# A change to a kernel

A Trainium2 kernel in raw Bass. Each change is traced through the code before it is run; then its result is given, and at the end why.

## The inputs

The reference program's inputs, by name, type and shape:

~~~text
r_item_emb_d128: float32 [2048, 128]
r_item_id: int32 [2048]
r_likes_level: int32 [2048]
r_views_level: int32 [2048]
r_item_seq: int32 [2048, 50]
L0_rec_item_table: float32 [91718, 128]
L0_rec_cate_table: float32 [11, 128]
L0_rec_mm_w: float32 [128, 128]
L0_rec_mm_b: float32 [128]
L0_rec_mm_ln_g: float32 [128]
L0_rec_mm_ln_b: float32 [128]
L0_rec_aw1: float32 [512, 64]
L0_rec_ab1: float32 [64]
L0_rec_aw2: float32 [64, 1]
L0_rec_ab2: float32 [1]
L0_rec_se_w1: float32 [5, 2]
L0_rec_se_b1: float32 [2]
L0_rec_se_w2: float32 [2, 5]
L0_rec_se_b2: float32 [5]
L0_rec_bil_W: float32 [4, 128, 128]
L0_rec_cross_K: float32 [2, 1920, 1920]
L0_rec_cross_bias: float32 [2, 1920]
L0_rec_w1: float32 [1920, 512]
L0_rec_b1: float32 [512]
L0_rec_ln1g: float32 [512]
L0_rec_ln1b: float32 [512]
L0_rec_w2: float32 [512, 256]
L0_rec_b2: float32 [256]
L0_rec_ln2g: float32 [256]
L0_rec_ln2b: float32 [256]
L0_rec_w3: float32 [256, 1]
L0_rec_b3: float32 [1]
~~~

## The kernel

This version passes the check below. Parts that the changes do not touch are left out, as marked.

~~~python
from contextlib import ExitStack
import concourse.bass as bass
from concourse import mybir
ALU = mybir.AluOpType
ACT = mybir.ActivationFunctionType
AX = mybir.AxisListType
F32 = mybir.dt.float32
F32R = mybir.dt.float32r
I32 = mybir.dt.int32
P = 128
EMB = 128
SEQ = 50
HID = 64
FIELDS = 5
FEATS = FIELDS + FIELDS * (FIELDS - 1) // 2
TILES = (4, 4, 4, 4)
# ... lines 17 to 20 left out
GRP = 10
SUB = 5
NG = SEQ // GRP
# ... lines 24 to 30 left out
SBUFS = 3
BANKS = 3
# ... lines 33 to 35 left out
DMA = 16
# ... lines 37 to 47 left out
for _name, _n in (("g1", 4), ("lb1", 4), ("g2", 2), ("lb2", 2), ("w3", 2 * TPC * TPC), ("cb", 2 * FEATS), ("ab1t", 1), ("aw2h", 2)):
# ... lines 49 to 51 left out
BLOCKS = 2 * FEATS * UNITS
STREAM = BLOCKS + FEATS
STEPS = 2 * FEATS
EARLY = 2
EXTRA = FEATS * UNITS
LEAD = 3
OPEN_TILES = 3
OPEN_STEPS = LEAD + NG * OPEN_TILES
EARLY_AT = OPEN_STEPS
# ... lines 61 to 69 stand in the diff
class Step:
# ... lines 71 to 81 stand in the diff
    plan[-1].last = True
    for k in range(FEATS):
        plan.append(Step(0, k, (0, EARLY), k * UNITS))
        plan[-1].early = True
    for c in range(CHUNKS):
# ... lines 87 to 92 stand in the diff
    where = group_steps()
# ... lines 94 to 112 stand in the diff
def link(eng, sem, ins):
    ins.then_inc(sem, 1)
    eng.wait_ge(sem, 1).then_inc(sem, -1)
def build(nc, idx_d, table_d, cate_d, embT_d, rows_d, cols_d, mmw_d, aw1_d, bil_d, kx_d, w1_d, w2_d, out_d, ntiles):
    assert sum(TILES) == ntiles
    with ExitStack() as ctx:
# ... lines 119 to 122 left out
        def sem(name):
            return ctx.enter_context(nc.semaphore(name))
        dnn_d = nc.dram_tensor("dnn_scratch", (ntiles, P, FEATS, P), F32, kind="Internal").ap()
        img_d = nc.dram_tensor("img_scratch", (ntiles, P, EMB), F32, kind="Internal").ap()
        xps = ps("xps", [P, BANKS + 1, 512])
        FCB = BANKS
# ... lines 129 to 135 stand in the diff
        spare = xps[:, 0:2, :].rearrange("p k n -> p (k n)")
        tps2 = spare[:, 0:SUB * P]
        gps2 = spare[:, SUB * P:(SUB + 1) * P]
        hscore2 = xps[:, 2, 0:GRP]
        x_at = -(-nc.sbuf_base // 32) * 32
        x1f = sb("x1f", [P, TPC, FEATS, P])
        x0f = sb("x0f", [P, TPC, FEATS, P])
        assert nc.sbuf_base == x_at + 8 * TPC * FEATS * P
        X1l = nc.alloc_sbuf_tensor_at("X1l", [P, TPC, FEATS, P], F32R, offset=x_at)
        X0l = nc.alloc_sbuf_tensor_at("X0l", [P, TPC, FEATS, P], F32R, offset=x_at + 4 * TPC * FEATS * P)
        X0h = sb("X0h", [P, TPC, FEATS, P], F32R)
        X1h = sb("X1h", [P, TPC, FEATS, P], F32R)
# ... lines 148 to 153 left out
        eT = sb("eT", [P, 2, SUB * P])
# ... lines 155 to 158 left out
        tT = sb("tT", [P, 2, P])
# ... lines 160 to 169 left out
        cb = tiny[:, 0:2]
# ... lines 171 to 183 left out
        tgt = sb("tgt", [P, EMB])
# ... lines 185 to 199 left out
        ident = sb("ident", [P, P])
# ... lines 201 to 216 left out
        def col(name, k, n=1):
            a, _ = COLS[name]
            return cols[:, a + k:a + k + n]
# ... lines 220 to 232 left out
        img_landed = [sem(f"img_landed{i}") for i in range(SBUFS)]
        act_done = sem("act_done")
# ... lines 235 to 242 left out
        x_ready = sem("x_ready")
        x0_free = sem("x0_free")
        bank_free = sem("bank_free")
# ... lines 246 to 250 left out
        feat_landed = [sem(f"feat_landed{i}") for i in range(SBUFS)]
        e_landed = [sem(f"e_landed{i}") for i in range(NG)]
        S_free = sem("S_free")
        tp_ready = sem("tp_ready")
        tp_free = sem("tp_free")
        tp2_ready = sem("tp2_ready")
        tp2_free = sem("tp2_free")
        eT_ready = sem("eT_ready")
        eT_free = sem("eT_free")
# ... lines 260 to 263 left out
        weighed = sem("weighed")
        e_free = sem("e_free")
        sum_done = sem("sum_done")
# ... lines 267 to 272 stand in the diff
        m_ready = sem("m_ready")
        fvar_ready = sem("fvar_ready")
        fsd_ready = sem("fsd_ready")
        tgt_ready = sem("tgt_ready")
        tT_ready = sem("tT_ready")
# ... lines 278 to 292 left out
        plan = make_plan()
        opening, early = plan[:EARLY_AT], plan[EARLY_AT:CHUNK_AT]
# ... lines 295 to 306 left out
        def by_tile(x, tiles):
            return x.rearrange("p (t b) -> p t b", b=P)[:, tiles[0]:tiles[1], :]
        def some(x, p):
            return x[:, p.tiles[0]:p.tiles[1], p.n, :]
        def fresh(p):
            return some((x1f, x0f)[p.layer], p)
        def e_sub(g, u, s):
            return e[:, g * GRP + 2 * s + u, :]
        block = ctx.enter_context(nc.Block())
        @block.sync
        def _(sp):
            sp.dma_start(idx_all[:], idx_d).then_inc(idx_in, DMA)
            sp.dma_start(dn[:].rearrange("p f b -> p (f b)"), embT_d).then_inc(img_in, DMA)
            sp.dma_start(mmw, mmw_d).then_inc(img_in, DMA)
            sp.dma_start(img_rows.rearrange("p q n -> p (q n)"), rows_d[:, 0:IMG_ROWS]).then_inc(img_in, DMA)
            sp.dma_start(rows[:], rows_d[:, IMG_ROWS:NROWS]).then_inc(consts_in, DMA)
            sp.dma_start(cols[:], cols_d).then_inc(consts_in, DMA)
            sp.dma_start(aw1, aw1_d.rearrange("(q p) n -> p q n", p=P)).then_inc(consts_in, DMA)
            sp.dma_start(bil[:], bil_d.rearrange("i d e -> d i e")).then_inc(late_in, DMA)
            sp.dma_start(w2[:], w2_d.rearrange("(k p) n -> p k n", p=P)).then_inc(late_in, DMA)
            for w in range(TOTAL):
# ... lines 328 to 331 left out
                sp.dma_start(raw[:, raw_slot(w), 0:width(w)], src).then_inc(raw_landed[raw_slot(w)], DMA)
            sp.wait_ge(out_stored, CHUNKS * DMA)
        @block.gpsimd
        def _(pool):
            nc.gpsimd.memset(ident[:], 0.0).then_inc(ident_z, 1)
# ... lines 337 to 339 left out
            pool.wait_ge(idx_in, DMA)
            def gather(dst, table, t, s, landed):
# ... lines 342 to 344 left out
                ).then_inc(landed, DMA)
# ... lines 346 to 352 left out
            for t in range(ntiles):
                for g in range(NG):
# ... lines 355 to 358 left out
                    for s in range(g * GRP, (g + 1) * GRP):
                        gather(e[:, s, :], table_d, t, s, e_landed[g])
                        if (s + 1) % (GRP if t < OPEN_TILES else SUB) == 0:
                            pool.wait_ge(e_landed[g], (t * GRP + s + 1 - g * GRP) * DMA)
        @block.tensor
        def _(pe):
            mm = nc.tensor.matmul
            def images():
                pe.wait_ge(img_in, 3 * DMA)
# ... lines 368 to 379 stand in the diff
                for s in range(SUB):
                    last = nc.tensor.transpose(tps2[:, s * P:(s + 1) * P], e_sub(g, 1, s), ident[:])
                if swing:
# ... lines 383 to 388 stand in the diff
                nc.tensor.transpose(gps, tgt[:], ident[:]).then_inc(tp_ready, 1)
            def hidden(shared=True):
                pe.wait_ge(te_ready, 1).then_inc(te_ready, -1)
                for a, b in ((0, 512), (512, SUB * P)):
                    if a and shared:
                        pe.wait_ge(hscore_free, 1).then_inc(hscore_free, -1)
                    for u in range(2):
                        last = mm(hsum[u * HID:(u + 1) * HID, a:b], A12[:], eT[:, u, a:b], start=True, stop=False)
                    if b == SUB * P:
                        last.then_inc(eT_free, 2)
                    for u in range(2):
                        last = mm(hsum[u * HID:(u + 1) * HID, a:b], A3[:], teT[:, u, a:b], start=False, stop=True)
                last.then_inc(h_ready, 1)
            def score(to=hscore):
                pe.wait_ge(hid_ready, 1).then_inc(hid_ready, -1)
                for s in range(SUB):
                    last = mm(to[:, 2 * s:2 * s + 2], hidT[:, s * P:(s + 1) * P], col("aw2h", 0, 2), start=True, stop=True)
                last.then_inc(score_ready, 1)
            def head_share(t):
                par = t % 2
                pe.wait_ge(tT_ready, 1).then_inc(tT_ready, -1)
                pe.wait_ge(bank4_free, 1).then_inc(bank4_free, -1)
                mm(mps[:, P:2 * P], A02[:], tT[:, par, :], start=True, stop=True)
                mm(mps[:, 2 * P:2 * P + 1], tT[:, par, :], avec[:], start=True, stop=True).then_inc(m_ready, 1)
# ... lines 413 to 418 left out
            def tail_turn(t):
                pe.wait_ge(se_ready, 1).then_inc(se_ready, -1)
                pe.wait_ge(tp_free, 1).then_inc(tp_free, -1)
                for f in range(FIELDS):
                    last = nc.tensor.transpose(tps[:, f * P:(f + 1) * P], S[:, t % SBUFS, f, :], ident[:])
                last.then_inc(tp_ready, 1)
            def tail_bilinear():
                pe.wait_ge(seT_ready, 1).then_inc(seT_ready, -1)
                pe.wait_ge(bank4_free, 1).then_inc(bank4_free, -1)
                for i in range(4):
                    last = mm(mps[:, i * P:(i + 1) * P], bil[:, i, :], dn[:, i, :], start=True, stop=True)
                last.then_inc(m_ready, 1)
# ... lines 431 to 438 stand in the diff
                pe.wait_ge(w_ready, 1).then_inc(w_ready, -1)
                for i in range(KG):
                    k = kg * KG + i
                    if p.n == 0:
                        pe.wait_ge(x_ready, 1).then_inc(x_ready, -1)
# ... lines 444 to 446 left out
                    m2 = mm(out, wl, Xh[:, a:b, k, :], start=False, stop=(k == FEATS - 1))
                    if i == 0:
                        m0.then_inc(split_free, 1)
                        if p.chunk and p.k == 0 and kg == 0:
# ... lines 451 to 455 left out
            def w1_products(c):
                T = TILES[c]
                assert T > 1
                tiles = [b for b in (0, 1, 3, 2) if b < T]
                whole = FEATS - LOOK if c == CHUNKS - 1 else FEATS
                order = [(k, b) for k in range(whole) for b in tiles] + [(k, b) for b in range(T) for k in range(whole, FEATS)]
                for k, b in order:
                    if b == 0:
                        pe.wait_ge(w_ready, 1).then_inc(w_ready, -1)
                        pe.wait_ge(x_ready, 1).then_inc(x_ready, -1)
                    if k == 0 and b < BANKS:
                        pe.wait_ge(bank_free, 1).then_inc(bank_free, -1)
# ... lines 468 to 486 left out
                for b in range(T, BANKS):
                    pe.wait_ge(bank_free, 1).then_inc(bank_free, -1)
# ... lines 489 to 511 left out
            def fc_w3(T):
                pe.wait_ge(bank4_free, 1).then_inc(bank4_free, -1)
                for js in pairs(T):
                    pe.wait_ge(g_ready, 1).then_inc(g_ready, -1)
                    for j in js:
                        for k in range(H2 // P):
                            last = mm(mps[0:T, 0:P], col("w3", (k * TPC + j) * TPC, T), g2T([j], k)[:, 0, :],
                                      start=(j == 0 and k == 0), stop=(j == T - 1 and k == H2 // P - 1))
                last.then_inc(logits_ready, 1)
            def opening_step(p):
                if p.summed:
                    pe.wait_ge(hscore_free, 1).then_inc(hscore_free, -1)
                    score(hscore2)
                if p.open:
                    hidden(shared=p.last)
                if p.pair is not None:
                    tail_bilinear()
                if p.lift is not None:
# ... lines 530 to 542 stand in the diff
                T, k = p.fc, p.k
                products(p, 0)
                if T and 2 <= k < T + 2:
                    fc_turn1(k - 2)
                if p.open:
                    hidden()
                if p.pair is not None:
                    tail_bilinear()
                if p.grp:
# ... lines 552 to 558 stand in the diff
                    fc_turn2(pairs(T)[0])
                if T > 2 and k == T + 4:
                    fc_turn2(pairs(T)[1])
                if T and k == T + 5:
                    fc_w3(T)
                products(p, 2)
                if T and 2 <= k < T + 2:
# ... lines 566 to 572 stand in the diff
            images()
            pe.wait_ge(ident_ok, 1)
            pe.wait_ge(consts_ok, 1)
            for p in opening:
                if p.lift == 0:
# ... lines 578 to 587 stand in the diff
                if j < T:
                    fc_turn1(j, j)
                if j:
                    fc_w2(j - 1, j - 1)
            for q, js in enumerate(pairs(T)):
# ... lines 593 to 595 left out
        def _(act):
            af = nc.scalar.activation
            def done(ins):
                link(act, act_done, ins)
            def images():
                act.wait_ge(img_var, 1).then_inc(img_var, -1)
                af(img_sd, img_mv[:, :, 1], ACT.Sqrt, bias=eps[:]).then_inc(img_sd_ready, 1)
                act.wait_ge(img_norm, 1).then_inc(img_norm, -1)
                flat = dn[:].rearrange("p t n -> p (t n)")
                af(flat, flat, ACT.Gelu).then_inc(img_gelu, 1)
                act.wait_ge(img_gelu, 1).then_inc(img_gelu, -1)
                act.dma_start(img_d.rearrange("t p n -> p t n"), dn[:]).then_inc(img_stored, DMA)
                act.wait_ge(img_stored, DMA)
# ... lines 609 to 620 stand in the diff
                if swing is not None:
                    af(tT[:, swing % 2, :], gps2, ACT.Copy).then_inc(tT_ready, 1)
                done(af(eT[:, 1, :], tps2, ACT.Copy))
                act.sem_inc(tp2_free, 1)
                act.sem_inc(eT_ready, 1)
            def copy_tT(t):
                act.wait_ge(tp_ready, 1).then_inc(tp_ready, -1)
                done(af(tT[:, t % 2, :], gps, ACT.Copy))
                act.sem_inc(tp_free, 1)
                act.sem_inc(tT_ready, 1)
            def exps(g):
                act.wait_ge(sc_ready, 1).then_inc(sc_ready, -1)
                if g:
                    af(corr[:, g:g + 1], nmax[:, g - 1:g], ACT.Exp, scale=-1.0, bias=nmax[:, g:g + 1])
                done(af(pw[:], sc[:, g, :], ACT.Exp, bias=nmax[:, g:g + 1], accum_out=gsum[:, g:g + 1]))
                act.sem_inc(p_ready, 1)
            def weigh(g):
                for s in range(GRP):
                    x = e[:, g * GRP + s, :]
                    last = af(x, x, ACT.Copy, scale=pw[:, s:s + 1])
                last.then_inc(weighed, 1)
            def tail_gate():
                act.wait_ge(gate_ready, 1).then_inc(gate_ready, -1)
                af(g5[:], g5[:], ACT.Exp, scale=-1.0).then_inc(gexp_ready, 1)
            def tail_copy(t, opened=False):
                if 0 < t <= TILES[0]:
                    act.wait_ge(dn_free, 1).then_inc(dn_free, -1)
                elif t:
                    act.wait_ge(dnn_stored, DMA * (t - TILES[0]))
# ... lines 650 to 653 left out
                else:
                    act.wait_ge(tp_ready, 1).then_inc(tp_ready, -1)
                    done(af(dn[:, 0:FIELDS, :].rearrange("p s b -> p (s b)"), tps, ACT.Copy))
                    act.sem_inc(tp_free, 1)
                act.sem_inc(S_free, 1)
                act.sem_inc(seT_ready, 1)
            def tail_store(t):
                act.wait_ge(dn_full, 1).then_inc(dn_full, -1)
                act.dma_start(dnn_d[t], dn[:, 0:FEATS, :]).then_inc(dnn_stored, DMA)
            def tail_hi(j):
                act.wait_ge(dn_full, 1).then_inc(dn_full, -1)
                af(X0h[:, j, :, :], dn[:, 0:FEATS, :], ACT.Copy).then_inc(hi_done, 1)
            def w_hi(w):
                rs, n = raw_slot(w), width(w)
                act.wait_ge(raw_landed[rs], DMA).then_inc(raw_landed[rs], -DMA)
                if w >= LOOK:
                    act.wait_ge(split_free, 1).then_inc(split_free, -1)
                af(Wh[:, split_slot(w), 0:n], raw[:, rs, 0:n], ACT.Copy).then_inc(hi_done, 1)
            def rows_load(c):
                act.wait_ge(x1_free, 1).then_inc(x1_free, -1)
                act.wait_ge(dnn_stored, DMA * (BASE[c] + TILES[c] - TILES[0]))
                for i, (a, b) in enumerate(LOADS):
                    act.dma_start(x1f[:, 0:TILES[c], a:b, :],
                                  dnn_d[BASE[c]:BASE[c] + TILES[c], :, a:b, :].rearrange("t p f b -> p t f b")).then_inc(rows_landed[i], DMA)
            def r_hi(c, k):
                for i, (a, _) in enumerate(LOADS):
                    if k == a:
                        act.wait_ge(rows_landed[i], c * DMA)
                act.wait_ge(x0_free, 1).then_inc(x0_free, -1)
                T = TILES[c]
                af(X0h[:, 0:T, k, :], x1f[:, 0:T, k, :], ACT.Copy).then_inc(hi_done, 1)
            def x_hi(p):
                act.wait_ge(xnew_ready, 1).then_inc(xnew_ready, -1)
                af(some((X1h, X0h)[p.layer], p), fresh(p), ACT.Copy).then_inc(xhi_done, 1)
            def fc_sd(T):
                act.wait_ge(fvar_ready, 1).then_inc(fvar_ready, -1)
                af(fsd[:, 0:T], fmv[:, 0:T, 1], ACT.Sqrt, bias=eps[:]).then_inc(fsd_ready, 1)
# ... lines 691 to 708 left out
            def fc_exp(c):
                T = TILES[c]
                act.wait_ge(logits_ready, 1).then_inc(logits_ready, -1)
                if c:
                    act.wait_ge(out_stored, c * DMA)
# ... lines 714 to 716 left out
            def fc_out(c):
                act.wait_ge(probs_ready, 1).then_inc(probs_ready, -1)
                act.dma_start(out_d[BASE[c]:BASE[c] + TILES[c], :], probs[0:TILES[c], :]).then_inc(out_stored, DMA)
            def load_table(func):
                done(af(warm, eps[:], func))
            def unit(w):
                if w + LOOK < TOTAL:
                    w_hi(w + LOOK)
            def opening_step(p):
                if p.fetch is not None:
                    head_fetch(p.fetch)
                if p.lift is not None:
                    tail_copy(p.lift, opened=True)
# ... lines 730 to 736 stand in the diff
                    copy_tT(p.swing)
                if p.gate is not None:
                    tail_gate()
                if p.summed:
                    exps(p.summed[1])
# ... lines 742 to 747 stand in the diff
                    r_hi(c, FEATS - 1)
                if T and k == T + 6:
                    fc_exp(c - 1)
                if T and k == T + 7:
                    fc_out(c - 1)
                if p.pair is not None:
                    tail_copy(p.pair)
                unit(p.first)
                if p.fetch is not None:
                    head_fetch(p.fetch)
                if p.summed:
                    exps(p.summed[1])
                    weigh(p.summed[1])
                if p.prev:
                    x_hi(p.prev)
                if p.gate is not None:
                    tail_gate()
                if p.grp:
                    copy_eT(0)
                unit(p.first + 1)
# ... lines 768 to 774 stand in the diff
                    fc_gelu2(pairs(T)[0])
# ... lines 776 to 785 stand in the diff
                for k in range(FEATS):
                    unit(EXTRA + c * STREAM + BLOCKS + k)
                    if k == 0:
                        x_hi(chunks[c][-1])
# ... lines 790 to 794 left out
            act.sem_inc(S_free, SBUFS)
            act.sem_inc(tp_free, 1)
            act.sem_inc(tp2_free, 1)
            act.sem_inc(eT_free, 2)
            act.wait_ge(consts_ok, 1).then_inc(consts_ok, -1)
            images()
            for p in opening:
                opening_step(p)
                if p.k == 6:
# ... lines 804 to 813 stand in the diff
            fc_sd(T)
            load_table(ACT.Gelu)
            for j in range(T):
# ... lines 817 to 820 left out
            for q, js in enumerate(pairs(T)):
# ... lines 822 to 826 left out
        def _(dve):
# ... lines 828 to 850 left out
            def head_aim(t):
                par, b = t % 2, t % SBUFS
                dve.wait_ge(img_landed[b], (t // SBUFS + 1) * DMA)
                dve.wait_ge(feat_landed[b], (t // SBUFS + 1) * (3 * DMA))
                done(v.tensor_tensor(tgt[:], S[:, b, 2, :], S[:, b, 3, :], ALU.add))
                dve.sem_inc(tgt_ready, 1)
                done(v.tensor_scalar(keep[:, par, :], idx_all[:, t, 0:SEQ], 0.0, None, ALU.not_equal))
                done(v.tensor_scalar(mbias[:, par, :], idx_all[:, t, 0:SEQ], 0.0, MASKED, ALU.is_equal, ALU.mult))
            def head_neg(t):
                par = t % 2
                dve.wait_ge(m_ready, 1).then_inc(m_ready, -1)
                done(v.tensor_scalar(negT[:, par, :], mps[:, P:2 * P], col("ab1t", 0), -1.0, ALU.add, ALU.mult))
                done(v.tensor_scalar(cb[:, par:par + 1], mps[:, 2 * P:2 * P + 1], aconst[:], None, ALU.add))
                dve.sem_inc(bank4_free, 1)
            def times_target(t):
                par = t % 2
                dve.wait_ge(eT_ready, 2).then_inc(eT_ready, -2)
                v.tensor_tensor(teT[:].rearrange("p u (s b) -> p (u s) b", b=P), eT[:].rearrange("p u (s b) -> p (u s) b", b=P),
                                tT[:, par:par + 1, :].to_broadcast([P, GRP, P]), ALU.mult).then_inc(te_ready, 1)
            def hidden_max(t):
                par = t % 2
                dve.wait_ge(h_ready, 1).then_inc(h_ready, -1)
                v.tensor_tensor(hidT[:].rearrange("p (s b) -> p s b", s=SUB), hsum.rearrange("p (s b) -> p s b", s=SUB),
                                negT[:, par:par + 1, :].to_broadcast([P, SUB, P]), ALU.max).then_inc(hid_ready, 1)
            def softmax_max(t, g, scores=hscore):
                par = t % 2
                k = slice(g * GRP, (g + 1) * GRP)
                dve.wait_ge(score_ready, 1).then_inc(score_ready, -1)
                done(v.scalar_tensor_tensor(out=sc[:, g, :], in0=scores, scalar=cb[:, par:par + 1], in1=keep[:, par, k],
                                            op0=ALU.add, op1=ALU.mult))
                dve.sem_inc(hscore_free, 1)
                done(v.tensor_tensor(sc[:, g, :], sc[:, g, :], mbias[:, par, k], ALU.add))
                done(v.tensor_reduce(gmax[:], sc[:, g, :], AX.X, ALU.max))
                before = nmax[:, g - 1:g] if g else -LEAST
                v.tensor_scalar(nmax[:, g:g + 1], gmax[:], -1.0, before, ALU.mult, ALU.min).then_inc(sc_ready, 1)
# ... lines 886 to 894 left out
            def history(t, g):
                par = t % 2
                softmax_sum(g)
                dve.wait_ge(weighed, 1).then_inc(weighed, -1)
                x = e[:, g * GRP:(g + 1) * GRP, :].rearrange("p s d -> p d s")
                done(v.tensor_reduce(hist[:] if g else acc[:, par, :], x, AX.X, ALU.add))
                dve.sem_inc(e_free, 1)
                if g:
                    done(v.scalar_tensor_tensor(out=acc[:, par, :], in0=acc[:, par, :], scalar=corr[:, g:g + 1],
                                                in1=hist[:], op0=ALU.mult, op1=ALU.add))
            def tail_fold(t):
# ... lines 906 to 921 left out
            def tail_gate_apply(t):
                b = t % SBUFS
                dve.wait_ge(gexp_ready, 1).then_inc(gexp_ready, -1)
                done(v.tensor_scalar(g5[:], g5[:], 1.0, None, ALU.add))
                done(v.reciprocal(g5[:], g5[:]))
                done(v.tensor_tensor(S[:, b, :, :], S[:, b, :, :],
                                     g5[:].rearrange("p (f o) -> p f o", o=1).to_broadcast([P, FIELDS, EMB]), ALU.mult))
                dve.sem_inc(se_ready, 1)
            def tail_pairs():
                dve.wait_ge(m_ready, 1).then_inc(m_ready, -1)
                at = FIELDS
                for i in range(4):
                    n = FIELDS - 1 - i
                    v.tensor_tensor(dn[:, at:at + n, :], dn[:, i + 1:FIELDS, :],
                                    mps[:, i * P:(i + 1) * P].rearrange("p (o b) -> p o b", o=1).to_broadcast([P, n, P]),
                                    ALU.mult).then_inc(dve_done, 1)
                    at += n
                dve.wait_ge(dve_done, 4).then_inc(dve_done, -4)
                dve.sem_inc(bank4_free, 1)
                dve.sem_inc(dn_full, 1)
            def tail_lo(j):
                dve.wait_ge(hi_done, 1).then_inc(hi_done, -1)
                hi = X0h[:, j, :, :].bitcast(F32)
                done(v.tensor_tensor(X0l[:, j, :, :], dn[:, 0:FEATS, :], hi, ALU.subtract))
                dve.sem_inc(dn_free, 1)
# ... lines 947 to 954 left out
            def r_lo(c, k):
                T = TILES[c]
                dve.wait_ge(hi_done, 1).then_inc(hi_done, -1)
                v.tensor_tensor(X0l[:, 0:T, k, :], x1f[:, 0:T, k, :], X0h[:, 0:T, k, :].bitcast(F32),
                                ALU.subtract).then_inc(x_ready, 1)
            def x_sum(p):
                v.tensor_tensor(fresh(p), some(X0h, p).bitcast(F32), some(X0l, p).bitcast(F32), ALU.add).then_inc(sum_done, 1)
# ... lines 962 to 968 stand in the diff
                dve.sem_inc(bank_free, 1)
                if p.layer == 1:
                    done(v.tensor_tensor(fresh(p), fresh(p), some(X1h, p).bitcast(F32), ALU.add))
                    done(v.tensor_tensor(fresh(p), fresh(p), some(X1l, p).bitcast(F32), ALU.add))
                dve.sem_inc(xnew_ready, 1)
                if p.k == STEPS - 1 and p.chunk + 1 < CHUNKS:
                    dve.sem_inc(x1_free, 1)
            def x_lo(p):
                Xh, Xl = ((X1h, X1l), (X0h, X0l))[p.layer]
                dve.wait_ge(xhi_done, 1).then_inc(xhi_done, -1)
                low = v.tensor_tensor(some(Xl, p), fresh(p), some(Xh, p).bitcast(F32), ALU.subtract)
                if not p.early:
                    low.then_inc(x_ready, 1)
            def unit(w):
                if w + LOOK < TOTAL:
                    w_lo(w + LOOK)
            def unit_out(w):
                if w + LOOK < TOTAL:
                    w_out()
# ... lines 988 to 1015 left out
            def h1_bias(b):
                done(v.tensor_tensor(h1[:, b, :], xps[:, b, :], row("b1"), ALU.add))
                dve.sem_inc(bank_free if b < BANKS else bank4_free, 1)
            def h1_rest(c):
# ... lines 1020 to 1022 left out
                if TILES[c] < BANKS:
                    dve.sem_inc(bank_free, BANKS - TILES[c])
            def opening_step(p):
# ... lines 1026 to 1029 left out
                if p.open:
                    hidden_max(p.open[0])
                if p.grp:
                    times_target(p.grp[0])
                if p.pair is not None:
                    tail_pairs()
                if p.gate is not None:
                    tail_gate_apply(p.gate)
                if p.summed:
                    history(*p.summed)
                if p.fold is not None:
                    tail_fold(p.fold)
                if p.aim is not None:
# ... lines 1043 to 1048 stand in the diff
                if c and k == 0:
                    r_lo(c, FEATS - 1)
                if prev:
                    x_sum(prev)
                if p.summed:
                    softmax_max(*p.summed)
                if T and k == 0:
                    h1_rest(c - 1)
                unit(p.first)
                if prev:
                    x_scale(prev)
                unit_out(p.first)
                if T and 3 <= k < T + 3:
                    fc_bias2(k - 3)
                if p.neg is not None:
                    head_neg(p.neg)
                if prev:
                    x_end(prev)
# ... lines 1067 to 1069 left out
                if p.open:
                    hidden_max(p.open[0])
                if p.summed:
                    history(*p.summed)
                unit(p.first + 1)
# ... lines 1075 to 1094 stand in the diff
                    head_aim(p.aim)
                if T and k == 0:
                    for j in range(T):
# ... lines 1098 to 1105 left out
            def w1_stage(c):
                for k in range(FEATS):
                    if k == 0:
                        x_sum(chunks[c][-1])
                        x_scale(chunks[c][-1])
                        x_end(chunks[c][-1])
                    if k == FEATS - 1 and c + 1 < CHUNKS:
                        dve.wait_ge(mm_done, 1).then_inc(mm_done, -1)
                        h1_bias(0)
                    unit(EXTRA + c * STREAM + BLOCKS + k)
                    unit_out(EXTRA + c * STREAM + BLOCKS + k)
                    if k == 0:
                        x_lo(chunks[c][-1])
# ... lines 1119 to 1125 stand in the diff
            dve.wait_ge(consts_in, (NCONST - 1) * DMA)
            done(v.tensor_tensor(A02[:, 0:HID], aw1[:, 0, :], aw1[:, 2, :], ALU.add))
            done(v.tensor_copy(A02[:, HID:2 * HID], A02[:, 0:HID]))
            part = x1f[:, 0, 2, 0:HID]
# ... lines 1130 to 1137 left out
            done(v.tensor_scalar(col("cb", 0, FEATS), col("cb", 0, FEATS), 1.0, None, ALU.add))
            dve.sem_inc(consts_ok, 2)
            dve.wait_ge(idx_in, DMA)
            images()
            for p in opening:
                opening_step(p)
                if p.k == 6:
                    for w in range(LOOK):
                        w_lo(w)
# ... lines 1147 to 1156 stand in the diff
                dve.wait_ge(mm_done, 1).then_inc(mm_done, -1)
                h1_bias(j)
                fc_stats(j, h1[:, j, :])
            if T < BANKS:
                dve.sem_inc(bank_free, BANKS - T)
# ... lines 1162 to 1169 left out
def kernel(**inputs):
# ... lines 1171 to 1175 left out
    tiles = batch // P
# ... lines 1177 to 1204 left out
    for name, a in host.items():
        a = np.ascontiguousarray(a)
        arrays[f"in_{name}"] = a
        args.append(nc.dram_tensor(f"in_{name}", a.shape, mybir.dt.from_np(a.dtype), kind="ExternalInput").ap())
# ... lines 1209 to 1212 left out
~~~

## The check

Each version is built for the chip and then run in the instruction-level simulator with its race detector on. The run must end, and the outputs must be finite and agree with the reference within bounds. A version can fail by a data race, a semaphore race, a deadlock, NaN or inf, wrong values, a read of memory that it has not written, or a refusal by the build. The simulator fills memory that was never written with NaN and refuses most reads of bytes that still belong to an earlier tile.

## Change 1, to the kernel above

~~~diff
--- before.py
+++ after.py
@@ -61,9 +61,8 @@
 CHUNK_AT = EARLY_AT + FEATS
 def group_steps():
     where = [[LEAD + NG * j + g for g in range(NG)] for j in range(OPEN_TILES)]
-    where.append([EARLY_AT + k for k in (1, 3, 5, 7, 9)])
-    where.append([EARLY_AT + k for k in (11, 13)] + [CHUNK_AT + k for k in (1, 3, 5)])
-    where += [[CHUNK_AT + k for k in ks] for ks in ((7, 8, 9, 11, 12), (14, 15, 16, 17, 18), (20, 21, 22, 23, 24))]
+    where += [[EARLY_AT + 2 * (NG * j + g) for g in range(NG)] for j in range(3)]
+    where += [[CHUNK_AT + FEATS + NG * j + g for g in range(NG)] for j in range(2)]
     for c in range(1, CHUNKS - 1):
         where += [[CHUNK_AT + STEPS * c + 1 + 6 * j + g for g in range(NG)] for j in range(4)]
     return where
@@ -71,11 +70,14 @@
     def __init__(self, chunk, k, tiles=None, first=None):
         self.chunk, self.k, self.tiles, self.first = chunk, k, tiles, first
         self.layer, self.n = (None, None) if chunk is None else divmod(k, FEATS)
-        self.early = self.last = False
+        self.early = self.half = self.last = False
+        self.takes_bank2 = chunk == 0 and k == FEATS + 2
+        self.to_bank2 = False
+        self.bank = None if chunk is None else self.n % BANKS
         self.prev = None
-        self.grp = self.open = self.summed = None
+        self.grp = self.timed = self.open = self.scored = self.summed = None
         self.fetch = self.aim = self.swing = self.share = self.neg = None
-        self.fold = self.gate = self.lift = self.pair = None
+        self.fold = self.gate = self.lift = self.pair = self.spread = None
         self.fc = TILES[chunk - 1] if chunk else 0
 def make_plan():
     plan = [Step(None, k) for k in range(OPEN_STEPS)]
@@ -87,6 +89,9 @@
         for k in range(STEPS):
             tiles = (EARLY if c == 0 and k < FEATS else 0, TILES[c])
             plan.append(Step(c, k, tiles, EXTRA + c * STREAM + k * UNITS))
+    for i, p in enumerate(plan[EARLY_AT:EARLY_AT + 2 * FEATS]):
+        p.half, p.bank = True, i % 2
+        p.to_bank2 = i == 2 * (FEATS - 1)
     for p, q in zip(plan, plan[1:]):
         if p.chunk is not None and q.chunk == p.chunk:
             q.prev = p
@@ -94,19 +99,37 @@
     assert len(where) == sum(TILES)
     for t, ks in enumerate(where):
         for g, k in enumerate(ks):
-            plan[k].grp = plan[k + 1].open = plan[k + 2].summed = (t, g)
-            assert plan[k].chunk is None or plan[k].swing is None
-        s, last = ks[0], ks[-1]
-        if s < OPEN_STEPS:
+            if plan[k].half:
+                opened = k + 2
+                scored = opened + 1 if plan[opened].half else opened
+            else:
+                opened = scored = k + 1
+                if plan[opened].half:
+                    scored = opened + 1
+                elif plan[opened].chunk is None and not plan[opened].last:
+                    scored = None
+            summed = k + 2 if scored is None else scored + 1
+            plan[k].grp = plan[k + 1 if plan[k].half else k].timed = (t, g)
+            assert plan[opened].open is plan[summed].summed is None
+            plan[opened].open = plan[summed].summed = (t, g)
+            if scored is not None:
+                assert plan[scored].scored is None
+                plan[scored].scored = (t, g)
+        s = ks[0]
+        if s < OPEN_STEPS or t == OPEN_TILES:
             fetch, aim, swing = max(s - 5, 0), s - 3, s - 2
+        elif s <= CHUNK_AT + STEPS:
+            fetch, aim, swing = s - 6, s - 4, s - 2
         else:
             fetch, aim, swing = s - 6, s - 4, s - 1
             assert plan[swing].grp is None
-        plan[fetch].fetch = plan[aim].aim = plan[swing].swing = plan[s - 1].share = plan[s].neg = t
-        plan[last + 2].fold = plan[last + 3].gate = plan[last + 4].lift = plan[last + 5].pair = t
+        plan[fetch].fetch = plan[aim].aim = plan[swing].swing = plan[s - 1].share = t
+        plan[s + 1 if plan[s].half else s].neg = t
+        gate = summed if plan[summed].half else summed + 1
+        plan[summed].fold = plan[gate].gate = plan[gate + 1].lift = plan[gate + 2].pair = t
+        plan[gate + 3 if plan[gate + 2].half else gate + 2].spread = t
         if t >= SBUFS:
-            lifted = where[t - SBUFS][-1] + 4
-            assert fetch > (lifted if lifted < OPEN_STEPS else lifted + 1)
+            assert any(p.pair == t - SBUFS for p in plan[:fetch])
     return plan
 LOADS = ((0, 8), (8, FEATS))
 SPLITS = {4: (0, 1), 5: (2, 3), 6: (4,), 7: (5,), 8: (6,), 9: (7,), 10: (8, 9), 11: (10,), 12: (11,), 13: (12,), 14: (13,)}
@@ -129,7 +152,9 @@
         mps = xps[:, FCB, :]
         aps = ps("aps", [P, 2 * 512])
         tps = aps[:, 0:SUB * P]
-        gps = aps[:, SUB * P:(SUB + 1) * P]
+        gps = aps[:, 6 * P:7 * P]
+        tps6 = aps[:, 0:6 * P]
+        tps4 = xps[:, 2, 0:4 * P]
         hps = ps("hps", [P, 2 * 512])
         hsum = hps[:, 0:SUB * P]
         hscore = hps[:, SUB * P:SUB * P + GRP]
@@ -267,6 +292,7 @@
         scaled = sem("scaled")
         hid_ready = sem("hid_ready")
         hscore_free = sem("hscore_free")
+        bank2_free = sem("bank2_free")
         score_ready = sem("score_ready")
         lo_done = sem("lo_done")
         bank4_free = sem("bank4_free")
@@ -368,12 +394,15 @@
                 for t in range(ntiles):
                     last = mm(xps[:, t // 4, (t % 4) * P:(t % 4 + 1) * P], dn[:, t, :], mmw, start=True, stop=True)
                 last.then_inc(img_mm, 1)
-            def transposes(t, g, u):
+            def transposes(t, g, u, swing=False):
                 if u == 0:
                     pe.wait_ge(e_landed[g], (t + 1) * (DMA * GRP))
                 pe.wait_ge(tp_free, 1).then_inc(tp_free, -1)
                 for s in range(SUB):
                     last = nc.tensor.transpose(tps[:, s * P:(s + 1) * P], e_sub(g, u, s), ident[:])
+                if swing:
+                    pe.wait_ge(tgt_ready, 1).then_inc(tgt_ready, -1)
+                    last = nc.tensor.transpose(gps, tgt[:], ident[:])
                 last.then_inc(tp_ready, 1)
             def transposes2(t, g, swing):
                 pe.wait_ge(tp2_free, 1).then_inc(tp2_free, -1)
@@ -383,6 +412,16 @@
                     pe.wait_ge(tgt_ready, 1).then_inc(tgt_ready, -1)
                     last = nc.tensor.transpose(gps2, tgt[:], ident[:])
                 last.then_inc(tp2_ready, 1)
+            def transposes10(t, g, swing):
+                pe.wait_ge(e_landed[g], (t + 1) * (DMA * GRP))
+                pe.wait_ge(tp_free, 1).then_inc(tp_free, -1)
+                for i in range(GRP):
+                    out = tps6[:, i * P:(i + 1) * P] if i < 6 else tps4[:, (i - 6) * P:(i - 5) * P]
+                    last = nc.tensor.transpose(out, e_sub(g, i // SUB, i % SUB), ident[:])
+                if swing:
+                    pe.wait_ge(tgt_ready, 1).then_inc(tgt_ready, -1)
+                    last = nc.tensor.transpose(gps, tgt[:], ident[:])
+                last.then_inc(tp_ready, 1)
             def head_turn():
                 pe.wait_ge(tgt_ready, 1).then_inc(tgt_ready, -1)
                 pe.wait_ge(tp_free, 1).then_inc(tp_free, -1)
@@ -431,8 +470,10 @@
             def products(p, kg):
                 Xh, Xl = (X0h, X0l) if p.layer == 0 else (X1h, X1l)
                 a, b = p.tiles
-                out = by_tile(xps[:, p.n % BANKS, :], p.tiles)
-                if kg == 0:
+                out = by_tile(xps[:, p.bank, :], p.tiles)
+                if kg == 0 and p.takes_bank2:
+                    pe.wait_ge(bank2_free, 1).then_inc(bank2_free, -1)
+                elif kg == 0:
                     pe.wait_ge(bank_free, 1).then_inc(bank_free, -1)
                 w = p.first + kg
                 high, low = split_slot(w), raw_slot(w)
@@ -530,13 +571,29 @@
                     tail_turn2(p.lift)
                 if p.last:
                     transposes(*p.grp, 0)
-                    transposes(*p.grp, 1)
+                    transposes(*p.grp, 1, p.swing is not None)
                     score()
                 elif p.grp:
                     transposes(*p.grp, 0)
                     transposes2(*p.grp, p.swing is not None)
                 elif p.swing is not None:
                     head_turn()
+                if p.share is not None:
+                    head_share(p.share)
+            def half_step(p):
+                products(p, 0)
+                if p.scored:
+                    score()
+                if p.open:
+                    hidden()
+                if p.lift is not None:
+                    tail_turn(p.lift)
+                if p.grp:
+                    transposes10(*p.grp, p.swing is not None)
+                products(p, 1)
+                products(p, 2)
+                if p.pair is not None:
+                    tail_bilinear()
                 if p.share is not None:
                     head_share(p.share)
             def step(p):
@@ -552,7 +609,7 @@
                     transposes(*p.grp, 0)
                 products(p, 1)
                 if p.grp:
-                    transposes(*p.grp, 1)
+                    transposes(*p.grp, 1, p.swing is not None)
                 elif p.swing is not None:
                     head_turn()
                 if T and k == T + 3:
@@ -566,7 +623,7 @@
                     fc_w2(k - 2)
                 if p.share is not None:
                     head_share(p.share)
-                if p.open:
+                if p.scored:
                     score()
                 if p.lift is not None:
                     tail_turn(p.lift)
@@ -578,10 +635,10 @@
                     pe.wait_ge(late_in, 2 * DMA)
                 opening_step(p)
             for p in early:
-                step(p)
+                half_step(p)
             for c in range(CHUNKS):
                 for p in chunks[c]:
-                    step(p)
+                    (half_step if p.half else step)(p)
                 w1_products(c)
             T = TILES[-1]
             for j in range(T + 1):
@@ -609,12 +666,25 @@
             def head_fetch(t):
                 b = t % SBUFS
                 act.dma_start(S[:, b, 3, :], img_d[t]).then_inc(img_landed[b], DMA)
-            def copy_eT(u):
+            def copy_eT(u, swing=None):
                 act.wait_ge(tp_ready, 1).then_inc(tp_ready, -1)
                 act.wait_ge(eT_free, 1).then_inc(eT_free, -1)
+                if swing is not None:
+                    af(tT[:, swing % 2, :], gps, ACT.Copy).then_inc(tT_ready, 1)
                 done(af(eT[:, u, :], tps, ACT.Copy))
                 act.sem_inc(tp_free, 1)
                 act.sem_inc(eT_ready, 1)
+            def copy_eT10(swing):
+                act.wait_ge(tp_ready, 1).then_inc(tp_ready, -1)
+                act.wait_ge(eT_free, 2).then_inc(eT_free, -2)
+                if swing is not None:
+                    af(tT[:, swing % 2, :], gps, ACT.Copy).then_inc(tT_ready, 1)
+                flat = eT[:].rearrange("p u n -> p (u n)")
+                af(flat[:, 0:6 * P], tps6, ACT.Copy).then_inc(act_done, 1)
+                af(flat[:, 6 * P:GRP * P], tps4, ACT.Copy).then_inc(act_done, 1)
+                act.wait_ge(act_done, 2).then_inc(act_done, -2)
+                act.sem_inc(tp_free, 1)
+                act.sem_inc(eT_ready, 2)
             def copy_eT2(swing):
                 act.wait_ge(tp2_ready, 1).then_inc(tp2_ready, -1)
                 act.wait_ge(eT_free, 1).then_inc(eT_free, -1)
@@ -730,7 +800,7 @@
                 if p.grp:
                     copy_eT(0)
                     if p.last:
-                        copy_eT(1)
+                        copy_eT(1, p.swing)
                     else:
                         copy_eT2(p.swing)
                 elif p.swing is not None:
@@ -742,6 +812,29 @@
                     weigh(p.summed[1])
                 if p.pair is not None:
                     tail_hi(p.pair)
+            def half_step(p):
+                unit(p.first)
+                if p.fetch is not None:
+                    head_fetch(p.fetch)
+                if p.summed:
+                    exps(p.summed[1])
+                    weigh(p.summed[1])
+                unit(p.first + 1)
+                if p.prev:
+                    x_hi(p.prev)
+                unit(p.first + 2)
+                if p.gate is not None:
+                    tail_gate()
+                if p.spread is not None and p.spread < TILES[0]:
+                    tail_hi(p.spread)
+                elif p.spread is not None:
+                    tail_store(p.spread)
+                if p.pair is not None:
+                    tail_copy(p.pair)
+                if p.grp:
+                    copy_eT10(p.swing)
+                    if p.to_bank2:
+                        act.sem_inc(bank2_free, 1)
             def step(p):
                 c, k, T = p.chunk, p.k, p.fc
                 if c and k == 0:
@@ -768,7 +861,7 @@
                 if T and 2 <= k < T + 2:
                     fc_gelu1(k - 2)
                 if p.grp:
-                    copy_eT(1)
+                    copy_eT(1, p.swing)
                 elif p.swing is not None:
                     copy_tT(p.swing)
                 if T and k == T + 3:
@@ -776,10 +869,8 @@
                 if T > 2 and k == T + 4:
                     fc_gelu2(pairs(T)[1])
                 unit(p.first + 2)
-                if p.pair is not None and p.pair < TILES[0]:
-                    tail_hi(p.pair)
-                elif p.pair is not None:
-                    tail_store(p.pair)
+                if p.spread is not None:
+                    tail_store(p.spread)
                 if T and k in (1, T + 2):
                     fc_sd(T)
             def w1_stage(c):
@@ -804,10 +895,10 @@
                     for w in range(LOOK):
                         w_hi(w)
             for p in early:
-                step(p)
+                half_step(p)
             for c in range(CHUNKS):
                 for p in chunks[c]:
-                    step(p)
+                    (half_step if p.half else step)(p)
                 w1_stage(c)
             T = TILES[-1]
             load_table(ACT.Sqrt)
@@ -962,7 +1053,7 @@
             def x_scale(p):
                 dve.wait_ge(sum_done, 1).then_inc(sum_done, -1)
                 dve.wait_ge(mm_done, 1).then_inc(mm_done, -1)
-                v.scalar_tensor_tensor(out=fresh(p), in0=by_tile(xps[:, p.n % BANKS, :], p.tiles), scalar=col("cb", p.k),
+                v.scalar_tensor_tensor(out=fresh(p), in0=by_tile(xps[:, p.bank, :], p.tiles), scalar=col("cb", p.k),
                                        in1=fresh(p), op0=ALU.add, op1=ALU.mult).then_inc(scaled, 1)
             def x_end(p):
                 dve.wait_ge(scaled, 1).then_inc(scaled, -1)
@@ -1043,6 +1134,44 @@
                     head_aim(p.aim)
                 if p.pair is not None:
                     tail_lo(p.pair)
+            def half_step(p):
+                prev = p.prev
+                if p.summed:
+                    softmax_max(*p.summed)
+                unit(p.first)
+                unit_out(p.first)
+                if prev:
+                    x_sum(prev)
+                    x_scale(prev)
+                    x_end(prev)
+                unit(p.first + 1)
+                unit_out(p.first + 1)
+                if p.timed:
+                    times_target(p.timed[0])
+                if p.neg is not None:
+                    head_neg(p.neg)
+                if p.open and not p.grp:
+                    hidden_max(p.open[0])
+                if prev:
+                    x_lo(prev)
+                unit(p.first + 2)
+                unit_out(p.first + 2)
+                if p.open and p.grp:
+                    hidden_max(p.open[0])
+                if p.summed:
+                    history(*p.summed)
+                if p.fold is not None:
+                    tail_fold(p.fold)
+                if p.gate is not None:
+                    tail_gate_apply(p.gate)
+                if p.aim is not None:
+                    head_aim(p.aim)
+                if p.spread is not None:
+                    tail_pairs()
+                    if p.spread < TILES[0]:
+                        tail_lo(p.spread)
+                    if p.spread == TILES[0] - 1:
+                        dve.sem_inc(x_ready, FEATS)
             def step(p):
                 c, k, T = p.chunk, p.k, p.fc
                 prev = p.prev
@@ -1075,20 +1204,16 @@
                 if prev:
                     x_lo(prev)
                 unit_out(p.first + 1)
-                if p.pair is not None:
+                if p.spread is not None:
                     tail_pairs()
-                if p.grp:
-                    times_target(p.grp[0])
+                if p.timed:
+                    times_target(p.timed[0])
                 unit(p.first + 2)
                 unit_out(p.first + 2)
                 if T and k == T + 6:
                     fc_probs(c - 1)
                 if p.gate is not None:
                     tail_gate_apply(p.gate)
-                if p.pair is not None and p.pair < TILES[0]:
-                    tail_lo(p.pair)
-                    if p.pair == TILES[0] - 1:
-                        dve.sem_inc(x_ready, FEATS)
                 if p.fold is not None:
                     tail_fold(p.fold)
                 if p.aim is not None:
@@ -1119,7 +1244,7 @@
                     if c + 1 < CHUNKS:
                         for r in SPLITS.get(k, ()):
                             r_lo(c + 1, r)
-            dve.sem_inc(bank_free, BANKS)
+            dve.sem_inc(bank_free, 2)
             dve.sem_inc(bank4_free, 1)
             dve.sem_inc(hscore_free, 1)
             done(v.memset(eps[:], EPS))
@@ -1147,10 +1272,10 @@
                         w_out()
             dve.sem_inc(x_ready, FEATS)
             for p in early:
-                step(p)
+                half_step(p)
             for c in range(CHUNKS):
                 for p in chunks[c]:
-                    step(p)
+                    (half_step if p.half else step)(p)
                 w1_stage(c)
             c, T = CHUNKS - 1, TILES[-1]
             for j in range(T):
~~~

### Trace

1. Hunks in order.
- `group_steps`: new group positions for tiles 3 to 6.
- `Step`: fields `half`, `takes_bank2`, `to_bank2`, `bank`, `timed`, `scored`, `spread`.
- `make_plan`: thirty half steps on banks 0 and 1; new places for open, score, sum, heads and tails.
- PSUM views: `gps` moves to aps 768:896, `tps6` is aps 0:768, `tps4` is xps bank 2.
- Semaphore `bank2_free`.
- PE: `transposes` with swing, `transposes10`, `products` on `p.bank`, `half_step`.
- ACT: `copy_eT(u, swing)`, `copy_eT10`, `half_step`; `step` keeps only `tail_store`.
- DVE: `x_scale` on `p.bank`, `half_step`; the `x_ready` increment of `FEATS` moves into it; initial `bank_free` is 2.

2. Plan arithmetic. FEATS = 15, OPEN_STEPS = 3 + 15 = 18, EARLY_AT = 18, CHUNK_AT = 33. Half steps are indices 18 to 47. Groups: tiles 0..2 at 3..17; tile 3 at 18,20,22,24,26; tile 4 at 28..36; tile 5 at 38..46; tile 6 at 48..52; tile 7 at 53..57; then eight tiles in chunks 1 and 2. That makes 3+3+2+8 = 16, so the length assert holds.

3. Do the open/score/sum asserts hold at the seams? Group 15: open 16, no score, sum 17. Group 16: open 17, score 17, sum 18. Group 17: open 18, score 19, sum 20. Group 18: open 20, score 21, sum 22. Group 44: 46, 47, 48. Group 46: 48, 48, 49. Group 48: 49, 49, 50. There are no duplicates, and the asserts pass.

4. Tails. Tile 0: pair 12. Tile 1: pair 17. Tile 2: sum and gate 20, lift 21, pair 22, spread 23. Tile 3: last group 26, open 28, score 29, sum 30, gate 30, lift 31, pair 32; `plan[gate + 2].half` holds for 32, so spread is 33. Tile 4: pair 42, spread 43. Tile 5: gate 50, pair and spread 52. The fetches are 13, 22, 32, 42, 47 for tiles 3 to 7, after pairs 12, 17, 22, 32, 42; that assert passes.

5. Is the order on `m_ready` the same on PE and DVE? PE: bilinear t1 and share t3 at 17, bilinear t2 at 22, share t4 at 27, bilinear t3 at 32, share t5 at 37, bilinear t4 at 42, share t6 at 47, bilinear t5 then share t7 at 52. DVE: pairs t1 at 17, neg t3 at 19, pairs t2 at 23, neg t4 at 29, pairs t3 at 33, neg t5 at 39, pairs t4 at 43, neg t6 at 48, pairs t5 at 52, neg t7 at 53. They match.

6. Can `teT`, `hsum` or `hidT` be overwritten early? For group 20, DVE runs `hidden_max` of group 18 in step 20, which waits `h_ready` after the last A3 matmul, before `times_target` in step 21. PE's `score()` at 21 waits `hid_ready` before `hidden()` at 22 rewrites `hsum`. `softmax_max` at 22 waits `score_ready` before `hidden_max` rewrites `hidT`. These orders hold by `h_ready`, `hid_ready` and `score_ready`.

7. Bank 2. `hscore2` is last read by `softmax_max` in step 17; `hidden(shared=p.last)` waits the resulting `hscore_free` before step 18 writes `tps4`. The last `tps4` use is step 46, where ACT increments `bank2_free`, and index 50 (k = 17, bank 2) waits on it. Initial `bank_free` 2 covers banks 0 and 1. Each transpose output of 128 columns stays in one bank: `tps6` splits exactly at column 512, and `gps` begins at 768. ACT reads PSUM and writes SBUF `eT`, which is legal.

8. `tp_ready` order: PE does transposes10 at 20, `tail_turn` at 21, transposes10 at 22. ACT does `copy_eT10` at 20, then at 22 `tail_copy` before `copy_eT10`. They agree, and `tp_free` pairs the same way.

9. Now the moved `x_ready`. Consumers in `products`: `if p.n == 0: pe.wait_ge(x_ready, 1)`, once per k, 15 per step with n = 0. Step 18 takes the 15 given by `dve.sem_inc(x_ready, FEATS)` before the early loop. Step 33 is chunk 0, k = 0, n = 0, and wants 15 more. Who gives them? `x_lo` of steps 18..32 gives none (`if not p.early`), and `x_lo` in step 33 treats `prev` = step 32, also early. Only `if p.spread == TILES[0] - 1: dve.sem_inc(x_ready, FEATS)` is left, at the end of DVE half step 33. The removed code gave it at old last + 5 = 27 + 5 = 32, a step ahead of the consumer.

10. Does DVE reach that line without PE's step 33? Just before it stands `tail_lo(3)`, waiting `hi_done`. Its increment is `tail_hi(3)` in ACT half step 33, placed after `unit(p.first)`, `unit(p.first + 1)` and `unit(p.first + 2)`. Here `first` = EXTRA = 45 (UNITS = 3). `unit(45)` calls `w_hi(45 + LOOK)`, which is at or above LOOK and so runs `act.wait_ge(split_free, 1).then_inc(split_free, -1)`.

11. Which increments feed `split_free`? `if i == 0: m0.then_inc(split_free, 1)`, one per unit. Units 0..44 belong to steps 18..32, giving 45 increments; ACT's `unit(0)` to `unit(44)` used all 45. The 46th wait in `unit(45)` needs the first matmul of unit 45. In PE step 33 that matmul stands behind the `x_ready` wait at i = 0.

12. The cycle: PE unit 45 waits `x_ready`; DVE's increment waits `tail_lo(3)`, which needs `hi_done` from ACT `tail_hi(3)`; ACT stands in `unit(45)` on `split_free`, which PE's unit 45 must supply. DVE's own `unit(45)` precedes too, but the `w_lo` body is left out and is not needed for the cycle. The Trainium skill's overview states that each engine has its own instruction stream and synchronises only through semaphores, so ACT cannot pass its blocked wait to run `tail_hi`.

13. Could spare `split_free` credits break it? Three would be needed, since units 45, 46 and 47 all precede `tail_hi`. The printed starting increments on ACT and DVE contain none, and the PE stream opens with `images()`. The unguarded prefetch is exactly the first LOOK units, by `if w >= LOOK`, so the count balances without spares. Some initial lines are left out, which is the remaining doubt.

14. Do other spreads suffer this? Tile 2 at 23: PE step 23 has n = 5 and needs no `x_ready`, so its units run and ACT reaches `tail_hi(2)`. Tile 4 at 43 uses `tail_store`, and PE 43 does not need it. Only the one at 33 closes on itself.

15. Weighing: orders over PSUM, `eT`, `teT` and `mps` hold where printed, and the build's asserts pass. The cycle at index 33 is met on every schedule: tile 3's low split is published in the same step whose first matmul consumes it, behind weight splits that need that matmul. The forecast is a hang with PE on `x_ready`, ACT on `split_free` and DVE waiting on ACT.

Verdict before the run: it deadlocks (chance of passing: 10 in 100).

### Result

The version deadlocked.

~~~text
DeadlockException: Deadlock detected!
simulate(): machine quiescent with 5 timeline(s) still parked — deadlock:
  Core 0: PE waits for ACT, ACT waits for PE.
  Core 0: PE is stuck at I-4571 (EventSemaphore, just before kernel.py:420): tp_free (Sem149) is 0 and must be >= 1. ACT I-14842 (EventSemaphore, just after kernel.py:726) would add 1, but comes 11 instructions after I-14831, where ACT is stuck; 134 more instructions would add to it.
  Core 0: ACT is stuck at I-14831 (EventSemaphore, just before kernel.py:741): split_free (Sem128) is 0 and must be >= 1. PE I-4583 (Matmult, kernel.py:486) would add 1, but comes 12 instructions after I-4571, where PE is stuck; 451 more instructions would add to it.
  Core 0: SP is stuck at I-94 (EventSemaphore, just before kernel.py:358): w_free (Sem124) is 0 and must be >= 1. PE I-4585 (Matmult, kernel.py:488) would add 1, but comes 14 instructions after I-4571, where PE is stuck; 451 more instructions would add to it.
  Core 0: DVE is stuck at I-19324 (EventSemaphore, just before kernel.py:1041): hi_done (Sem129) is 0 and must be >= 1. ACT I-14832 (Activation, kernel.py:741) would add 1, but comes 1 instruction after I-14831, where ACT is stuck; 495 more instructions would add to it.
  Core 0: PL is stuck at I-1687 (EventSemaphore, just before kernel.py:368): e_free (Sem159) is 0 and must be >= 1. DVE I-19342 (EventSemaphore, just before kernel.py:1041) would add 1, but comes 18 instructions after I-19324, where DVE is stuck; 64 more instructions would add to it.
~~~

## Trying a fix

PE waits for `tp_free` in `transposes10`; ACT waits for `split_free` in `w_hi`. The counts fit half step 22, tile 2's `pair` and a group. PE's `tail_turn(2)` in step 21 took `tp_free`; `tail_copy(2)` returns it, eleven instructions past ACT I-14831. ACT is in `unit(p.first + 1)`, whose credit is PE I-4583, after ten transposes and a `w_ready` wait. The new ACT `half_step`, with `tail_copy` behind three units, closes this. Steps 32 and 42 repeat it. DVE's `hi_done`, SP's `w_free` and PL's `e_free` waits follow. The repair must run `tail_copy` before any unit, as `step` does. Separately, trace steps 9 to 12 hold for index 33, not yet reached: tile 3's `spread` must fall at 32, before the `x_ready` consumer.

~~~diff
--- before.py
+++ after.py
@@ -128,5 +128,5 @@
         gate = summed if plan[summed].half else summed + 1
         plan[summed].fold = plan[gate].gate = plan[gate + 1].lift = plan[gate + 2].pair = t
-        plan[gate + 3 if plan[gate + 2].half else gate + 2].spread = t
+        plan[gate + 3 if plan[gate + 2].half and t != TILES[0] - 1 else gate + 2].spread = t
         if t >= SBUFS:
             assert any(p.pair == t - SBUFS for p in plan[:fetch])
@@ -814,4 +814,6 @@
                     tail_hi(p.pair)
             def half_step(p):
+                if p.pair is not None:
+                    tail_copy(p.pair)
                 unit(p.first)
                 if p.fetch is not None:
@@ -830,6 +832,4 @@
                 elif p.spread is not None:
                     tail_store(p.spread)
-                if p.pair is not None:
-                    tail_copy(p.pair)
                 if p.grp:
                     copy_eT10(p.swing)
~~~

`tail_copy` at the head of ACT step 22 needs only PE's `tail_turn` of step 21 and an older `dn_free`, so `tp_free` returns before PE's second unit. With tile 3 spread at 32, PE's bilinear, `tail_pairs`, `tail_hi` and `tail_lo` finish without step 33, and `hi_done` keeps one order on ACT and DVE. The semaphore counts are unchanged. The risk is a third fault at a later seam or in left-out lines; a pass is more likely than not. Chance of passing: 80 in 100.

The patched version passed the check.

The run confirms that the patched version completes with correct values; it was not run on a chip. The second and third hunks, which move `tail_copy`, cure step 22; the first, for index 33, was not tested alone. "The repair must run `tail_copy` before any unit" is too strong: the `split_free` credit that `unit(p.first)` takes comes from `products(p, 0)`, ahead of `transposes10`, and the run shows ACT past that unit, so a place right after it would do. Given up: ACT's first unit now waits behind the copy, and tile 3 loses its later spread.

## Why change 1 failed

The rule is that an in-order engine must not hold a credit's return behind a wait that the other engine can meet only after taking that credit. It follows from the code: PE reaches `products(p, 1)` only past `transposes10`. Before the change these steps ran through `step`, whose ACT side calls `tail_copy(p.pair)` ahead of `unit(p.first)`.

The second cycle, at index 33, has the same rule: the increment of `x_ready` by `FEATS` has to be reachable before the PE step that consumes it.

A chip would hang too: the Trainium skill's page on hangs names unsatisfiable semaphore waits as a usual cause.

The trace in hindsight. Right outcome, wrong cause first: steps 9 to 13 decided it with a cycle at step 33, while the run stopped at step 22. That later cycle follows from the printed code but was not reached; the patched version does not have it, since tile 3's spread becomes 32.
Step 8, "`tp_free` pairs the same way": the order agrees, but step 22's wait needs a `tail_copy` that stands behind ACT's second unit of that step.
Step 14, "ACT reaches `tail_hi(2)`": ACT never leaves step 22. Its "Only the one at 33 closes on itself" holds for the spreads it compares, but it did not ask the same of the pair steps, where 22 closes, and 32 and 42 are built alike.
Step 15, "The cycle at index 33 is met on every schedule" and "PE on `x_ready`": the run stops at index 22, with PE on `tp_free`.
Step 13 rested partly on left-out initial lines. ACT's place in step 22 fits its balance without spares: 12 units of steps 18 to 21 and the first of step 22 make 13 credits, and the fourteenth wait is unmet.

To carry over. When a change moves a wait on one engine, or the increment on another engine that meets it, list for each such wait its increment, and check that no wait ahead of that increment needs work that stands behind the first wait. Matching the order of acquires and releases on one semaphore is not enough; follow the second semaphore, here `split_free`, as well.
